# A change to a kernel

A Trainium2 kernel in raw Bass. Each change is traced through the code before it is run; then its result is given, and at the end why.

## The inputs

From the reference program:

~~~python
kernel_name = 'mk_decoder_preln_d1_seqx_r8_6e1b73'
~~~

The reference program's inputs, by name, type and shape:

~~~text
x: float32 [8, 128, 512]
ctx_4096: float32 [8, 128, 512]
itok_BxS2_0_2047: int32 [8, 128]
L0_attn_Wq_down: float32 [512, 64]
L0_attn_Wq_up: float32 [64, 512]
L0_attn_Wq_rope: float32 [512, 8192]
L0_attn_Wkv_down: float32 [512, 64]
L0_attn_Wk_up: float32 [64, 512]
L0_attn_Wv_up: float32 [64, 512]
L0_attn_Wk_rope: float32 [512, 64]
L0_attn_Wo: float32 [512, 512]
L0_xattn_Wq: float32 [512, 512]
L0_xattn_Wk: float32 [512, 128]
L0_xattn_Wv: float32 [512, 128]
L0_xattn_Wo: float32 [512, 512]
L0_ffn_gate_w: float32 [8, 512]
L0_ffn_base_w: float32 [512, 512]
L0_ffn_base_b: float32 [512]
L0_ffn_lora_A: float32 [8, 16, 512]
L0_ffn_lora_B: float32 [8, 512, 16]
~~~

## The kernel

This version passes the check below. Parts that the changes do not touch are left out, as marked.

~~~python
import math
from contextlib import ExitStack
import concourse.bass as bass
from concourse import mybir
F32 = mybir.dt.float32
F16 = mybir.dt.float16
I32 = mybir.dt.int32
ALU = mybir.AluOpType
ACT = mybir.ActivationFunctionType
AX = mybir.AxisListType
P = 128
B, S, DM = 8, 128, 512
TOK = B * S
KT = DM // P
HALF = TOK // 2
EPS = 1e-5
WS = 256.0
H, HD, RD, LAT = 128, 4, 64, 64
GH = 4
NG = H // GH
HT = H // KT
GW = GH * RD
CR = 3 * HD
CROW = RD
MROW = RD + GH * CR
MS = 16.0
ATT_SCALE = float(HD + RD) ** -0.5
VC = HD + 1
XH, NKV, XD_, THETA = 32, 8, 16, 10000.0
REP = XH // NKV
HF = XD_ // 2
XT_H = P // XD_
XS = float(XD_) ** -0.5
XVC = XD_ + 1
KW = NKV * XD_
NU = B * KT
TWO_PI = (6.28125, 0.0019340515136718750, 1.2556659146e-06)
MAGIC = 1.5 * 2 ** 23
E, R, SCALING = 8, 16, 2.0
AG = E * R + E
def build(nc, x, ctxT, pos, wdkr, wup, wvup, wqr, wo, xwq, xwkv, xwo, bw, ag, lb, bb, out):
    es = ExitStack()
    with es:
        def sem(name):
            return es.enter_context(nc.semaphore(name))
        top = [(nc.sbuf_base + 63) // 64 * 64]
        size = {F32: 4, F16: 2, I32: 4}
        def sb(name, shape, dt=F32):
            n = size[dt]
            for s in shape[1:]:
                n *= s
            at = top[0]
            top[0] = at + (n + 63) // 64 * 64
            return nc.alloc_sbuf_tensor_at(name, shape, dt, offset=at)
        xs = sb("xs", [P, B, DM])
        ident = sb("ident", [P, P])
# ... lines 57 to 63 left out
        krc = sb("krc", [P, B, NKV, XD_])
        xv = sb("xv", [P, B, NKV, XVC])
        xwo_sb = sb("xwo_sb", [P, KT, DM])
        bw_raw = sb("bw_raw", [P, KT, DM])
        ag_raw = sb("ag_raw", [P, KT, AG])
        posi = sb("posi", [P, B], I32)
        posf = sb("posf", [P, B])
        invf = sb("invf", [P, HF])
        ang = sb("ang", [P, B, HF])
        turns = sb("turns", [P, B, HF])
        red = sb("red", [P, 2, B, HF])
        sincos = sb("sincos", [P, 2, B, HF])
        cosq = sb("cosq", [P, B, HF])
        sinq = sb("sinq", [P, B, 2, HF])
        cosk = sb("cosk", [P, B, HF])
        sink = sb("sink", [P, B, 2, HF])
        mask = sb("mask", [P, XT_H])
        before = sb("before", [P, E, E])
        phase = top[0]
        XTh = sb("XTh", [P, KT, TOK], F16)
        XTl = sb("XTl", [P, KT, TOK], F16)
        Wraw = sb("Wraw", [P, 2, KT, GW])
        Wh = sb("Wh", [P, 2, KT, GW], F16)
        Wl = sb("Wl", [P, 2, KT, GW], F16)
        QC = sb("QC", [P, 2, 2, GH, HALF], F16)
        t2_at = top[0]
        QS = sb("QS", [P, 2, 2, GH, HALF], F16)
        KC = sb("KC", [P, 2, TOK], F16)
        KS = sb("KS", [P, TOK], F16)
        pr_at = top[0]
        PR = sb("PR", [P, B, GH * S])
        v_at = top[0]
        V = sb("V", [P, B, H, VC])
        Vg = sb("Vg", [P, 2, B, 32])
        os_at = top[0]
        OS = sb("OS", [P, 2, GH * S])
# ... lines 100 to 115 left out
        U = sb("U", [P, KT, TOK])
        SU = sb("SU", [P, KT, TOK])
# ... lines 118 to 125 left out
        ctx_raw = sb("ctx_raw", [P, KT, TOK])
        CTh = sb("CTh", [P, KT, TOK], F16)
        CTl = sb("CTl", [P, KT, TOK], F16)
        top[0] = phase
        lb_sb = sb("lb_sb", [P, DM])
        bias = sb("bias", [P, DM])
        Wxh = sb("Wxh", [P, KT, DM], F16)
        Wxl = sb("Wxl", [P, KT, DM], F16)
        bwh = sb("bwh", [P, KT, DM], F16)
        bwl = sb("bwl", [P, KT, DM], F16)
        agh = sb("agh", [P, KT, AG], F16)
        agl = sb("agl", [P, KT, AG], F16)
        kr = sb("kr", [P, B, NKV, REP, XD_])
        pn = sb("pn", [P, 3, 2, DM])
        Ah = sb("Ah", [P, 3, 2, KT, S], F16)
        Al = sb("Al", [P, 3, 2, KT, S], F16)
        rt = sb("rt", [P, 2, DM])
        qr = sb("qr", [P, 2, DM])
        KQ = sb("KQ", [P, 3, 2, P])
        KD = sb("KD", [P, 2, XT_H, S])
        xm = sb("xm", [P, 4, REP])
        XP = sb("XP", [P, 4, REP, S])
        XPT = sb("XPT", [P, 2, REP, S])
        rz = sb("rz", [P, XT_H])
        O2 = sb("O2", [P, 2, DM])
        O2T = sb("O2T", [P, 2, KT, S])
        lg = sb("lg", [P, E])
        ex = sb("ex", [P, E])
        mx = sb("mx", [P, 1])
        gt = sb("gt", [P, E, E])
        eq = sb("eq", [P, E, E])
        rank = sb("rank", [P, E])
        low = sb("low", [P, 2, E * R])
        lowT = sb("lowT", [P, 2, S])
        assert top[0] <= end1 - 4 * KT * TOK * 2
        PS = es.enter_context(nc.psum_tensor("PS", [P, 8, 512], F32))
        YD = nc.dram_tensor("q_content_parts", [H, CR, TOK], F16, kind="Internal").ap()
        XD = nc.dram_tensor("k_content_parts", [H, CR, TOK], F16, kind="Internal").ap()
        OD = nc.dram_tensor("head_outputs", [NG, GH * VC, GH, B, S], F32, kind="Internal").ap()
        s_x, s_wd, s_up, s_wo = sem("x_in"), sem("wd_in"), sem("up_in"), sem("wo_in")
        s_zero, s_fill, s_id = sem("zeroed"), sem("filled"), sem("ident_ready")
        s_con = sem("constants")
        s_dch, s_pch = sem("dve_chain"), sem("pool_chain")
        s_wds = sem("wd_split")
        s_c, s_ce, s_kl, s_kc = sem("c_ready"), sem("c_out"), sem("k_low"), sem("k_copied")
        s_u, s_uh, s_ul, s_uv = sem("up_ready"), sem("up_high"), sem("up_low"), sem("v_out")
        s_yx = sem("content_stored")
        s_w = [sem("w_in0"), sem("w_in1")]
        s_ws = sem("w_split")
# ... lines 175 to 185 left out
        s_wx, s_ctx, s_pos, s_ffn = sem("xw_in"), [sem(f"ctx_in{k}") for k in range(KT)], sem("pos_in"), sem("ffn_in")
        s_red, s_sc = sem("angles_ready"), sem("sincos_ready")
        s_kw, s_kvh, s_kvl = sem("kvw_in"), sem("ctx_high"), sem("ctx_low")
        s_kv, s_kvo, s_kvr, s_kx = sem("kv_ready"), sem("kv_out"), sem("k_roped"), sem("k_spread")
        s_xh, s_xl = sem("weights_high"), sem("weights_low")
        n_var = [sem(f"var_ready{n}") for n in range(3)]
        n_sd = [sem(f"rstd_ready{n}") for n in range(3)]
        n_xn = [sem(f"normed{n}") for n in range(3)]
        n_tp = [sem(f"normed_turned{n}") for n in range(3)]
        n_th = [sem(f"normed_high{n}") for n in range(3)]
        n_tl = [sem(f"normed_low{n}") for n in range(3)]
        s_xq, s_xqp, s_xqr = sem("xq_ready"), sem("xq_read"), sem("xq_roped")
        s_xt, s_kq, s_kd = sem("kq_turned"), sem("kq_out"), sem("kd_ready")
        s_s, s_xm, s_ex, s_pt, s_pe = sem("xs_ready"), sem("xmax_ready"), sem("xexp_ready"), sem("pT_ready"), sem("pT_out")
        s_xo, s_xon = sem("xo_ready"), sem("xo_out")
        s_ot, s_oT, s_o2, s_x2 = sem("oT_ready"), sem("oT_out"), sem("o2_ready"), sem("x2_ready")
        s_xb, s_lg, s_lge, s_ge = sem("bias_added"), sem("low_ready"), sem("logits_out"), sem("low_out")
        s_gx, s_gy = sem("gate_ready"), sem("gate_exp")
        s_lw, s_lt, s_lT, s_f, s_x3 = sem("low_weighted"), sem("lowT_ready"), sem("lowT_out"), sem("ffn_ready"), sem("x3_ready")
        bF = (6, 7)
        FIRST, LAST = -2 * KT, (B + 2) * KT
        bQ, bA, bB, bM, bO = (0, 1), (2, 3), (4, 5), 6, 7
        block = es.enter_context(nc.Block())
        def steps(eng, step, first, last, before, after):
            for g in before:
                step(g, g % 2)
            with eng.Fori(0, (last - first + 1) // 2) as i:
                step(2 * i + first, 1)
                step(2 * i + first + 1, 0)
            for g in after:
                step(g, g % 2)
        @block.sync
        def _(sp):
# ... lines 219 to 243 left out
            def contents(g, par):
                for j in range(GH):
                    r = CROW + CR * j
                    sp.dma_start(QC[r:r + CR, par, :, j, :], YD[bass.ds(g * GH + j, 1)].rearrange("h r k -> (h r) k")
                                 ).then_inc(s_y[par], 16)
                sp.dma_start(KC[CROW:MROW, par, :], XD[bass.ds(g * GH, GH)].rearrange("h r k -> (h r) k")
                             ).then_inc(s_y[par], 16)
            def q_again(g, par, t):
                sp.wait_ge(s_qh, 8 * g + 4 * (t + 1))
                sp.dma_start(QS[RD:P, par, t], QC[0:RD, par, t]).then_inc(s_qd[t], 16)
            def maxima(g, par, t):
                sp.wait_ge(s_me, 2 * g + t + 1)
                sp.dma_start(QC[MROW:MROW + 1, par, t], mT[:, t, :]).then_inc(s_md[t], 16)
            def outputs(g, t):
                sp.wait_ge(s_oe, 2 * g + t + 1)
                for b in range(4):
                    sp.dma_start(OD[bass.ds(g, 1), :, :, 4 * t + b, :].rearrange("a r j q -> (a r) j q"),
                                 OS[32 * b:32 * b + GH * VC, t, :]).then_inc(s_od[t], 16)
# ... lines 262 to 283 left out
            def gather(T):
                for t in range(2):
                    sp.wait_ge(s_od[t], 64 * (T + 1) * NG // KT)
                src = OD[T * NG // KT:(T + 1) * NG // KT].rearrange("g r j b q -> g r j (b q)")
                for j in range(GH):
                    rows = slice(j * P // GH, (j + 1) * P // GH)
                    sums = src[:, VC * j + HD:VC * (j + 1), j, :].to_broadcast([NG // KT, HD, TOK])
                    sp.dma_start(U[rows, T, :], src[:, VC * j:VC * j + HD, j, :]).then_inc(s_ud[T], 16)
                    sp.dma_start(SU[rows, T, :], sums).then_inc(s_ud[T], 16)
            steps(sp, step, 1, 24, [-1, 0], [])
# ... lines 294 to 300 left out
            sp.dma_start(lb_sb[:], lb).then_inc(s_ffn, 16)
            sp.dma_start(bias[:], bb.to_broadcast([P, DM])).then_inc(s_ffn, 16)
            for b in range(B):
                sp.wait_ge(s_x3, b + 1)
# ... lines 305 to 307 left out
        def _(pool):
            nc.gpsimd.memset(ident[:], 0.0).then_inc(s_pch, 1)
            pool.wait_ge(s_pch, 1)
            nc.gpsimd.affine_select(out=ident[:], in_=ident[:], compare_op=ALU.not_equal, fill=1.0,
                                    base=0, pattern=[[-1, P]], channel_multiplier=1).then_inc(s_id, 1)
            pool.wait_ge(s_id, 1)
            nc.gpsimd.memset(QC[RD:P], 0.0).then_inc(s_zero, 1)
            pool.wait_ge(s_zero, 1)
            nc.gpsimd.memset(KC[96:P], MS).then_inc(s_zero, 1)
            pool.wait_ge(s_zero, 2)
            nc.gpsimd.memset(Vg[:], 0.0).then_inc(s_zero, 1)
            nc.gpsimd.memset(power[:], -0.5)
            nc.gpsimd.memset(xv[:, :, :, XD_], 1.0)
            nc.gpsimd.memset(wscale[:], WS).then_inc(s_zero, 1)
            for i in range(HF):
                nc.gpsimd.memset(invf[:, i:i + 1], 1.0 / THETA ** (2 * i / XD_))
            nc.gpsimd.memset(before[:], 1.0)
            nc.gpsimd.memset(mask[:], 1.0).then_inc(s_con, 1)
            pool.wait_ge(s_con, 1)
            nc.gpsimd.affine_select(out=mask[:], in_=mask[:], compare_op=ALU.is_ge, fill=0.0, base=0,
                                    pattern=[[-XD_, XT_H]], channel_multiplier=1).then_inc(s_con, 1)
            nc.gpsimd.affine_select(out=before[:], in_=before[:], compare_op=ALU.is_gt, fill=0.0, base=0,
                                    pattern=[[1, E], [-1, E]], channel_multiplier=0).then_inc(s_con, 1)
            pool.wait_ge(s_con, 2)
            nc.gpsimd.affine_select(out=mask[:], in_=mask[:], compare_op=ALU.is_ge, fill=0.0, base=XD_ - 1,
                                    pattern=[[XD_, XT_H]], channel_multiplier=-1).then_inc(s_con, 1)
            pool.wait_ge(n_var[0], 1)
            nc.gpsimd.tensor_tensor(rstd[:, 0], rstd[:, 0], power[:].to_broadcast([P, B]), ALU.pow).then_inc(n_sd[0], 1)
            pool.wait_ge(s_kv, B)
            pool.wait_ge(s_kvr, B)
            nc.gpsimd.memset(V[:, :, :, HD], 1.0).then_inc(s_zero, 1)
            def split(g, par):
                if not isinstance(g, int) or g >= 2:
                    pool.wait_ge(s_q, 4 * (g - 1))
                pool.wait_ge(s_w[par], 8 * (g - par) + 16)
                scale = wscale[:].to_broadcast([P, KT, GW])
                nc.gpsimd.tensor_tensor(Wh[:, par], Wraw[:, par], scale, ALU.mult).then_inc(s_pch, 1)
                pool.wait_ge(s_pch, 2 * g + 2)
                nc.gpsimd.tensor_tensor(Wraw[:, par], Wraw[:, par], scale, ALU.mult).then_inc(s_pch, 1)
                pool.wait_ge(s_pch, 2 * g + 3)
                nc.gpsimd.tensor_tensor(Wl[:, par], Wraw[:, par], Wh[:, par], ALU.subtract).then_inc(s_ws, 1)
            def values(g, par):
                if not isinstance(g, int) or g >= 2:
                    pool.wait_ge(s_pv, 2 * (g - 1))
                nc.gpsimd.tensor_copy(
                    Vg[:, par, :, 0:GH * VC],
                    V[:].rearrange("p b h c -> p b (h c)")[:, :, bass.ds(g * (GH * VC), GH * VC)]).then_inc(s_vg, 1)
            pool.wait_ge(s_zero, 5)
            split(0, 0)
            split(1, 1)
            pool.wait_ge(s_ce, 4)
            for i in range(2):
                nc.gpsimd.tensor_copy(KC[0:RD, i, :], KS[0:RD, :]).then_inc(s_kc, 1)
            pool.wait_ge(s_uv, B)
            values(0, 0)
            def step(g, par):
                if not isinstance(g, int) or g + 2 < NG:
                    split(g + 2, par)
                if not isinstance(g, int) or g + 1 < NG:
                    values(g + 1, 1 - par)
            steps(pool, step, 1, 28, [0], [29, 30])
            pool.wait_ge(s_pv, 2 * NG)
            nc.gpsimd.tensor_copy(kr[:].rearrange("p b h r d -> p (b h) r d"),
                                  krc[:].rearrange("p b h d -> p (b h) d")[:, :, None, :].to_broadcast([P, B * NKV, REP, XD_])
                                  ).then_inc(s_kx, 1)
            def inverse(n, b):
                if 0 <= b < B:
                    pool.wait_ge(n_var[n], b + 1)
                    nc.gpsimd.tensor_tensor(rstd[:, n, b:b + 1], rstd[:, n, b:b + 1], power[:], ALU.pow).then_inc(n_sd[n], 1)
            inverse(1, 0)
            pool.wait_ge(s_ffn, 80)
            for u in range(FIRST, LAST):
                b, r = u // KT, u % KT
                if 0 <= u + 2 < NU:
                    v = u + 2
                    pool.wait_ge(s_kq, v + 1)
                    if v >= 2:
                        pool.wait_ge(s_s, 2 * (v - 1))
                    nc.gpsimd.tensor_tensor(KD[:, v % 2], KQ[:, v % 3, 0, None, :].to_broadcast([P, XT_H, S]),
                                            mask[:, :, None].to_broadcast([P, XT_H, S]), ALU.mult).then_inc(s_kd, 1)
                if r == 0 and 0 <= b + 1 < B:
                    v = b + 1
                    pool.wait_ge(s_xqp, v + 1)
                    if v >= 2:
                        pool.wait_ge(s_xt, KT * (v - 1))
                    nc.gpsimd.tensor_tensor(qr[:, v % 2], rt[:, 0], rt[:, 1], ALU.add).then_inc(s_xqr, 1)
                if r == 0 and 0 <= b - 2 < B:
                    v = b - 2
                    pool.wait_ge(n_xn[2], v + 1)
                    nc.gpsimd.tensor_tensor(xs[:, v, :], xs[:, v, :], bias[:], ALU.add).then_inc(s_xb, 1)
                if r == 3:
                    inverse(2, b - 1)
                    inverse(1, b + 3)
        @block.scalar
        def _(act):
            act.wait_ge(s_kw, 16)
            nc.scalar.activation(kvw_h[:], kvw_raw[:], ACT.Copy, scale=WS).then_inc(s_kvh, 1)
            for k in range(KT):
                act.wait_ge(s_ctx[k], 16)
                nc.scalar.activation(CTh[:, k], ctx_raw[:, k], ACT.Copy).then_inc(s_kvh, 1)
            act.wait_ge(s_red, 1)
            nc.scalar.activation(sincos[:].rearrange("p a b f -> p (a b f)"), red[:].rearrange("p a b f -> p (a b f)"),
                                 ACT.Sin).then_inc(s_sc, 1)
            act.wait_ge(s_zero, 4)
            for b in range(B):
                act.wait_ge(s_kv, b + 1)
                kv = PS[:, 4 + b % 2, :].rearrange("p (a h d) -> p a h d", h=NKV, d=XD_)
                nc.scalar.activation(krc[:, b], kv[:, 0], ACT.Copy, scale=1 / WS)
                nc.scalar.activation(xv[:, b, :, 0:XD_], kv[:, 1], ACT.Copy, scale=1 / WS).then_inc(s_kvo, 1)
            for b in range(B):
                act.wait_ge(n_tp[0], b + 1)
                nc.scalar.activation(XTh[:, :, b * S:(b + 1) * S],
                                     PS[:, b % 2, :].rearrange("p (k s) -> p k s", k=KT), ACT.Copy).then_inc(n_th[0], 1)
            act.wait_ge(s_c, 4)
            for t in range(2):
                sl = slice(t * HALF, (t + 1) * HALF)
                nc.scalar.activation(cT[:, sl], PS[:, 2 + t, :], ACT.Copy, scale=1 / WS).then_inc(s_ce, 1)
                nc.scalar.activation(KS[0:RD, sl], PS[0:RD, 4 + t, :], ACT.Copy, scale=1 / WS).then_inc(s_ce, 1)
            for u in range(16):
                act.wait_ge(s_u, u + 1)
                w, T, t = u // 8, u // 2 % 4, u % 2
                nc.scalar.activation(stg[:, 2 * w, T, t * HALF:(t + 1) * HALF], PS[:, (6, 7, 0, 1)[u % 4], :],
                                     ACT.Copy).then_inc(s_uh, 1)
            act.wait_ge(s_zero, 5)
            for b in range(B):
                act.wait_ge(s_u, 17 + b)
                nc.scalar.activation(V[:, b, :, 0:HD], PS[:, (6, 7, 0, 1)[b % 4], :].rearrange("p (h d) -> p h d", d=HD),
                                     ACT.Copy).then_inc(s_uv, 1)
            def q_high(g, par, c):
                t, p = c // 2, c % 2
                act.wait_ge(s_q, 4 * g + c + 1)
                for h in range(2):
                    nc.scalar.activation(QC[0:RD, par, t, 2 * p + h, :],
                                         PS[RD * h:RD * (h + 1), bQ[c % 2], :], ACT.Copy, scale=1 / WS).then_inc(s_qh, 1)
            def exps(g, b):
                act.wait_ge(s_b, 8 * g + b + 1)
                if not isinstance(g, int) or g >= 1:
                    act.wait_ge(s_pv, 2 * g - 1 + b // 4)
                nc.scalar.activation(PR[:, b, :], PS[:, bB[b % 2], :], ACT.Exp, scale=ATT_SCALE).then_inc(s_e, 1)
            def o_out(g, t):
                act.wait_ge(s_pv, 2 * g + t + 1)
                if not isinstance(g, int) or g >= 1:
                    act.wait_ge(s_od[t], 64 * g)
                nc.scalar.activation(OS[:, t, :], PS[:, bO, :], ACT.Copy).then_inc(s_oe, 1)
            def step(g, par):
                cur, nxt = not isinstance(g, int) or g >= 0, not isinstance(g, int) or g + 1 < NG
# ... lines 454 to 480 left out
            for h, w in ((Wxh, wx_raw), (bwh, bw_raw), (agh, ag_raw)):
                nc.scalar.activation(h[:], w[:], ACT.Copy, scale=WS).then_inc(s_xh, 1)
            def norm_high(n, b, bank, used):
                if 0 <= b < B:
                    act.wait_ge(n_tp[n], b + 1)
                    if b >= 2:
                        act.wait_ge(used, b - 1)
                    nc.scalar.activation(Ah[:, n, b % 2], PS[:, bank, :].rearrange("p (k s) -> p k s", k=KT),
                                         ACT.Copy).then_inc(n_th[n], 1)
            def exp_half(n):
                act.wait_ge(s_xm, n + 1)
                if n >= 4:
                    act.wait_ge(s_pt, n - 3)
                for j in range(REP):
                    last = nc.scalar.activation(XP[:, n % 4, j], PS[:, 2 + n % 3, j * S:(j + 1) * S], ACT.Exp,
                                                bias=xm[:, n % 4, j:j + 1])
                last.then_inc(s_ex, 1)
            for u in range(FIRST, LAST):
                b, r = u // KT, u % KT
                if 0 <= u + 2 < NU:
                    v = u + 2
                    act.wait_ge(s_xt, v + 1)
                    if v >= 3:
                        act.wait_ge(s_kd, v - 2)
                        act.wait_ge(s_s, 2 * (v - 2))
                    nc.scalar.activation(KQ[:, v % 3].rearrange("p a s -> p (a s)"), PS[:, 0, 0:2 * S], ACT.Copy).then_inc(s_kq, 1)
                if r == 1 and 0 <= b - 1 < B:
                    v = b - 1
                    act.wait_ge(s_ot, v + 1)
                    if v >= 2:
                        act.wait_ge(s_o2, v - 1)
                    nc.scalar.activation(O2T[:, v % 2], PS[:, bF[0], :].rearrange("p (k s) -> p k s", k=KT), ACT.Copy
                                         ).then_inc(s_oT, 1)
                if r == 2 and 0 <= b - 2 < B:
                    act.wait_ge(s_gx, b - 1)
                    nc.scalar.activation(ex[:], ex[:], ACT.Exp).then_inc(s_gy, 1)
                if r == 3 and 0 <= b - 2 < B:
                    v = b - 2
                    act.wait_ge(s_lt, v + 1)
                    if v >= 2:
                        act.wait_ge(s_f, v - 1)
                    nc.scalar.activation(lowT[:, v % 2], PS[:, bF[0], 0:S], ACT.Copy, scale=WS).then_inc(s_lT, 1)
                if 0 <= u + 1 < NU:
                    exp_half(2 * u + 2)
# ... lines 525 to 527 left out
                if r == 1:
                    if 0 <= b - 2 < B:
                        v = b - 2
                        act.wait_ge(s_lge, v + 1)
                        if v >= 2:
                            act.wait_ge(s_lt, v - 1)
                        nc.scalar.activation(low[:, v % 2, :], PS[:, bF[1], 0:E * R], ACT.Copy, scale=1 / WS).then_inc(s_ge, 1)
                    norm_high(1, b + 2, bF[0], s_xq)
        @block.vector
        def _(dve):
            chain = [0]
            def link(ins):
                chain[0] += 1
                ins.then_inc(s_dch, 1)
                dve.wait_ge(s_dch, chain[0])
            dve.wait_ge(s_pos, 16)
            dve.wait_ge(s_con, 4)
            link(nc.vector.tensor_copy(posf[:], posi[:]))
            link(nc.vector.tensor_tensor(ang[:], posf[:, :, None].to_broadcast([P, B, HF]),
                                         invf[:, None, :].to_broadcast([P, B, HF]), ALU.mult))
            for i, quarter in enumerate((0.0, 0.25)):
                r = red[:, i]
                link(nc.vector.tensor_scalar(turns[:], ang[:], 1 / (2 * math.pi), quarter, ALU.mult, ALU.add))
                link(nc.vector.tensor_scalar(turns[:], turns[:], MAGIC, None, ALU.add))
                link(nc.vector.tensor_scalar(turns[:], turns[:], MAGIC, None, ALU.subtract))
                src = ang[:]
                for part in TWO_PI:
                    link(nc.vector.scalar_tensor_tensor(r, turns[:], -part, src, ALU.mult, ALU.add))
                    src = r
# ... lines 557 to 561 left out
            dve.wait_ge(s_kvh, 1)
            nc.vector.scalar_tensor_tensor(kvw_l[:], kvw_raw[:], WS, kvw_h[:], ALU.mult, ALU.subtract).then_inc(s_kvl, 1)
            for k in range(KT):
                dve.wait_ge(s_kvh, k + 2)
                nc.vector.tensor_tensor(CTl[:, k], ctx_raw[:, k], CTh[:, k], ALU.subtract).then_inc(s_kvl, 1)
            dve.wait_ge(s_x, 16 * B)
            for b in range(B):
# ... lines 569 to 572 left out
            link(last)
            nc.vector.tensor_scalar(rstd[:, 0], mv[:, 0, :, 1], EPS, None, ALU.add).then_inc(n_var[0], 1)
            dve.wait_ge(n_sd[0], 1)
            for b in range(B):
                nc.vector.tensor_scalar(xn[:, b, :], xs[:, b, :], mv[:, 0, b, 0:1], rstd[:, 0, b:b + 1],
                                        ALU.subtract, ALU.mult).then_inc(n_xn[0], 1)
            dve.wait_ge(s_sc, 1)
            for co, si, f in ((cosq, sinq, XS / WS), (cosk, sink, 1.0)):
# ... lines 581 to 586 left out
            link(nc.vector.tensor_copy(wd_h[:], wd_raw[:]))
            nc.vector.tensor_tensor(wd_l[:], wd_raw[:], wd_h[:], ALU.subtract).then_inc(s_wds, 1)
            for b in range(B):
                dve.wait_ge(n_th[0], b + 1)
                sl = slice(b * S, (b + 1) * S)
                nc.vector.tensor_tensor(XTl[:, :, sl], PS[:, b % 2, :].rearrange("p (k s) -> p k s", k=KT),
                                        XTh[:, :, sl], ALU.subtract).then_inc(n_tl[0], 1)
            def rope(q, t, nh, b, co, si):
                q = q.rearrange("p (h a f) -> p h a f", a=2, f=HF)
                t = [t[:, i, :].rearrange("p (h a f) -> p h a f", a=2, f=HF) for i in range(2)]
                nc.vector.tensor_tensor(t[0], q, co[:, b, None, None, :].to_broadcast([P, nh, 2, HF]), ALU.mult)
                nc.vector.tensor_tensor(t[1][:, :, 0, :], q[:, :, 1, :], si[:, b, 0, None, :].to_broadcast([P, nh, HF]), ALU.mult)
                return nc.vector.tensor_tensor(t[1][:, :, 1, :], q[:, :, 0, :], si[:, b, 1, None, :].to_broadcast([P, nh, HF]), ALU.mult)
            for t in range(2):
                sl = slice(t * HALF, (t + 1) * HALF)
                dve.wait_ge(s_ce, 2 * t + 2)
                nc.vector.scalar_tensor_tensor(KS[RD:P, sl], PS[0:RD, 4 + t, :], 1 / WS, KS[0:RD, sl],
                                               ALU.mult, ALU.subtract).then_inc(s_kl, 1)
            for u in range(16):
                dve.wait_ge(s_uh, u + 1)
                w, T, t = u // 8, u // 2 % 4, u % 2
                sl = slice(t * HALF, (t + 1) * HALF)
                nc.vector.tensor_tensor(stg[:, 2 * w + 1, T, sl], PS[:, (6, 7, 0, 1)[u % 4], :],
                                        stg[:, 2 * w, T, sl], ALU.subtract).then_inc(s_ul, 1)
                if u % 2:
                    b = u // 2
                    dve.wait_ge(s_kvo, b + 1)
                    k = krc[:, b].rearrange("p h d -> p (h d)")
                    link(rope(k, krt, NKV, b, cosk, sink))
                    nc.vector.tensor_tensor(k, krt[:, 0], krt[:, 1], ALU.add).then_inc(s_kvr, 1)
                    dve.wait_ge(s_kvr, b + 1)
            def q_low(g, par, c):
                t, p = c // 2, c % 2
                for h in range(2):
                    dve.wait_ge(s_qh, 8 * g + 2 * c + h + 1)
                    j = 2 * p + h
                    nc.vector.scalar_tensor_tensor(QS[0:RD, par, t, j, :], PS[RD * h:RD * (h + 1), bQ[c % 2], :], 1 / WS,
                                                   QC[0:RD, par, t, j, :], ALU.mult, ALU.subtract).then_inc(s_ql, 1)
            def row_max(g, par, b):
                dve.wait_ge(s_a, 8 * g + b + 1)
                nc.vector.tensor_reduce(mneg[:, par, b // 4, :, b % 4],
                                        PS[:, bA[b % 2], :].rearrange("p (j k) -> p j k", j=GH),
                                        AX.X, ALU.max, negate=True).then_inc(s_m, 1)
            def max_out(g, t):
                dve.wait_ge(s_mt, 2 * g + t + 1)
                if not isinstance(g, int) or g >= 1:
                    dve.wait_ge(s_md[t], 16 * g)
                nc.vector.tensor_scalar(mT[:, t, :], PS[0:16, bM, 0:S], 1 / MS, None, ALU.mult).then_inc(s_me, 1)
# ... lines 635 to 653 left out
            def normalise(T, t):
                sl = slice(t * HALF, (t + 1) * HALF)
                dve.wait_ge(s_ud[T], 32 * GH)
                link(nc.vector.reciprocal(SU[:, T, sl], SU[:, T, sl]))
                nc.vector.tensor_tensor(U[:, T, sl], U[:, T, sl], SU[:, T, sl], ALU.mult).then_inc(s_un, 1)
# ... lines 659 to 668 left out
            def norm_stats(n, b):
                if 0 <= b < B:
                    link(nc.vector.bn_stats(stats[:, n, :], xs[:, b, :]))
                    link(nc.vector.bn_aggr(mv[:, n, b, :], stats[:, n, :]))
                    nc.vector.tensor_scalar(rstd[:, n, b:b + 1], mv[:, n, b, 1:2], EPS, None, ALU.add).then_inc(n_var[n], 1)
            def norm_rows(n, b):
                if 0 <= b < B:
                    dve.wait_ge(n_sd[n], b + 1)
                    if b >= 2:
                        dve.wait_ge(n_tp[n], b - 1)
                    nc.vector.tensor_scalar(pn[:, n, b % 2], xs[:, b, :], mv[:, n, b, 0:1], rstd[:, n, b:b + 1],
                                            ALU.subtract, ALU.mult).then_inc(n_xn[n], 1)
            def norm_low(n, b, bank):
                if 0 <= b < B:
                    dve.wait_ge(n_th[n], b + 1)
                    nc.vector.tensor_tensor(Al[:, n, b % 2], PS[:, bank, :].rearrange("p (k s) -> p k s", k=KT),
                                            Ah[:, n, b % 2], ALU.subtract).then_inc(n_tl[n], 1)
            def x_max(n):
                dve.wait_ge(s_s, n + 1)
                if n >= 4:
                    dve.wait_ge(s_ex, n - 3)
                nc.vector.tensor_reduce(xm[:, n % 4], PS[:, 2 + n % 3, :].rearrange("p (j k) -> p j k", j=REP),
                                        AX.X, ALU.max, negate=True).then_inc(s_xm, 1)
            def p_turned(n):
                dve.wait_ge(s_pt, n + 1)
                if n >= 2:
                    dve.wait_ge(s_xo, n - 1)
                nc.vector.tensor_copy(XPT[:, n % 2].rearrange("p j q -> p (j q)"), PS[:, 5, :]).then_inc(s_pe, 1)
            def x_outputs(u):
                b, t = u // KT, u % KT
                dve.wait_ge(s_xo, 2 * u + 2)
                if t == 0 and b >= 2:
                    dve.wait_ge(s_ot, b - 1)
                o = PS[:, 1, 0:XT_H * XVC].rearrange("p (h c) -> p h c", c=XVC)
                link(nc.vector.reciprocal(rz[:], o[:, :, XD_]))
                nc.vector.tensor_tensor(O2[:, b % 2, t * P:(t + 1) * P].rearrange("p (h d) -> p h d", d=XD_), o[:, :, 0:XD_],
                                        rz[:, :, None].to_broadcast([P, XT_H, XD_]), ALU.mult).then_inc(s_xon, 1)
                dve.wait_ge(s_xon, u + 1)
            def gate_first(b):
                dve.wait_ge(s_lg, b + 1)
                nc.vector.tensor_scalar(lg[:], PS[:, bF[1], E * R:AG], 1 / WS, None, ALU.mult).then_inc(s_lge, 1)
                dve.wait_ge(s_lge, b + 1)
                link(nc.vector.tensor_reduce(mx[:], lg[:], AX.X, ALU.max))
                nc.vector.tensor_scalar(ex[:], lg[:], mx[:], None, ALU.subtract).then_inc(s_gx, 1)
                one, other = lg[:, :, None].to_broadcast([P, E, E]), lg[:, None, :].to_broadcast([P, E, E])
                nc.vector.tensor_tensor(gt[:], other, one, ALU.is_gt)
                link(nc.vector.tensor_tensor(eq[:], other, one, ALU.is_equal))
                link(nc.vector.tensor_tensor(eq[:], eq[:], before[:], ALU.mult))
                link(nc.vector.tensor_tensor(gt[:], gt[:], eq[:], ALU.add))
                link(nc.vector.tensor_reduce(rank[:], gt[:], AX.X, ALU.add))
            def gate_last(b):
                dve.wait_ge(s_gy, b + 1)
                link(nc.vector.scalar_tensor_tensor(ex[:], rank[:], 1.5, ex[:], ALU.is_lt, ALU.mult))
                link(nc.vector.tensor_reduce(mx[:], ex[:], AX.X, ALU.add))
                link(nc.vector.reciprocal(mx[:], mx[:]))
                link(nc.vector.tensor_scalar(ex[:], ex[:], mx[:], SCALING, ALU.mult, ALU.mult))
                dve.wait_ge(s_ge, b + 1)
                l = low[:, b % 2, :].rearrange("p (e r) -> p e r", r=R)
                nc.vector.tensor_tensor(l, l, ex[:, :, None].to_broadcast([P, E, R]), ALU.mult).then_inc(s_lw, 1)
                dve.wait_ge(s_lw, b + 1)
            for b in range(B):
                dve.wait_ge(s_o1, b + 1)
                nc.vector.tensor_tensor(xs[:, b, :], xs[:, b, :], PS[:, (b + 6) % 8, :], ALU.add).then_inc(s_x1, 1)
                if b == 0:
                    dve.wait_ge(s_x1, 1)
                    norm_stats(1, 0)
            dve.wait_ge(s_x1, B)
            for u in range(FIRST, LAST):
# ... lines 737 to 739 left out
                if r == 0:
                    if 0 <= b - 3 < B:
                        v = b - 3
                        dve.wait_ge(s_f, v + 1)
                        dve.wait_ge(s_xb, v + 1)
                        nc.vector.scalar_tensor_tensor(xs[:, v, :], PS[:, bF[1], :], 1 / WS, xs[:, v, :],
                                                       ALU.mult, ALU.add).then_inc(s_x3, 1)
                    norm_rows(2, b - 2)
                    norm_rows(1, b + 2)
                    if 0 <= b + 1 < B:
                        v = b + 1
                        dve.wait_ge(s_xq, v + 1)
                        if v >= 1:
                            dve.wait_ge(s_xqr, v)
                        rope(PS[:, bF[0], :], rt, XH, v, cosq, sinq).then_inc(s_xqp, 1)
                for h in range(2):
                    if 0 <= u < NU:
                        p_turned(2 * u + h)
                    if 0 <= u + 1 < NU:
                        x_max(2 * u + 2 + h)
                if r == 0:
                    norm_low(2, b - 2, bF[1])
                if r == 1:
                    if 0 <= b - 2 < B:
                        gate_first(b - 2)
                    norm_low(1, b + 2, bF[0])
                if r == 2:
                    if 0 <= b - 2 < B:
                        gate_last(b - 2)
                    if 0 <= b - 1 < B:
                        v = b - 1
                        dve.wait_ge(s_o2, v + 1)
                        nc.vector.tensor_tensor(xs[:, v, :], xs[:, v, :], PS[:, bF[1], :], ALU.add).then_inc(s_x2, 1)
                        dve.wait_ge(s_x2, v + 1)
                if r == 3:
# ... lines 775 to 779 left out
            nc.vector.scalar_tensor_tensor(xs[:, v, :], PS[:, bF[1], :], 1 / WS, xs[:, v, :],
                                           ALU.mult, ALU.add).then_inc(s_x3, 1)
        @block.tensor
        def _(pe):
            mm = nc.tensor.matmul
            def parts(bank, xh, xl, wh, wl, c0, c1, start=True, stop=True):
                for k in range(KT):
                    for n, (xt, wt) in enumerate([(xh, wh), (xh, wl), (xl, wh)]):
                        last = mm(PS[:, bank, 0:c1 - c0], xt[:, k], wt[:, k, c0:c1],
                                  start=(start and k == 0 and n == 0), stop=(stop and k == KT - 1 and n == 2))
                return last
# ... lines 791 to 817 left out
            for u in range(24):
# ... lines 819 to 823 left out
                if u < 16:
                    w, T, t = u // 8, u // 2 % 4, u % 2
                    r = LAT * w
                    mm(PS[:, bank, :], up[r:r + LAT, T * P:(T + 1) * P], cT[r:r + LAT, t * HALF:(t + 1) * HALF],
                       start=True, stop=True).then_inc(s_u, 1)
                else:
                    b = u - 16
# ... lines 831 to 848 left out
            def rough_scores(g, par, b):
                if b == 0:
                    pe.wait_ge(s_y[par], (g - par) * 40 + 80)
                if b % 4 == 0:
                    pe.wait_ge(s_qh, 8 * g + b + 4)
                if not isinstance(g, int) or g >= 1 or b >= 2:
                    pe.wait_ge(s_m, 8 * g + b - 1)
                for j in range(GH):
                    last = mm(PS[:, bA[b % 2], j * S:(j + 1) * S], QC[0:MROW, par, b // 4, j, b % 4 * S:(b % 4 + 1) * S],
                              KC[0:MROW, par, b * S:(b + 1) * S], start=True, stop=True)
                last.then_inc(s_a, 1)
            def max_turn(g, par, t):
                pe.wait_ge(s_m, 8 * g + 4 * t + 4)
                if not isinstance(g, int) or g >= 1 or t >= 1:
                    pe.wait_ge(s_me, 2 * g + t)
                nc.tensor.transpose(PS[0:16, bM, 0:S], mneg[:, par, t].rearrange("p j b -> p (j b)"), ident[:]).then_inc(s_mt, 1)
            def scores(g, par, b):
                t = b // 4
                if b % 4 == 0:
                    pe.wait_ge(s_md[t], 16 * (g + 1))
                    pe.wait_ge(s_qd[t], 16 * (g + 1))
                    pe.wait_ge(s_ql, 8 * g + 4 * t + 4)
                if not isinstance(g, int) or g >= 1 or b >= 2:
                    pe.wait_ge(s_e, 8 * g + b - 1)
                mm(PS[:, bB[b % 2], :].rearrange("p (j q) -> p j q", j=GH), KC[0:MROW + 1, par, b * S:(b + 1) * S],
                   QC[0:MROW + 1, par, t, :, b % 4 * S:(b % 4 + 1) * S], start=True, stop=False)
                mm(PS[:, bB[b % 2], :].rearrange("p (j q) -> p j q", j=GH), KS[:, b * S:(b + 1) * S],
                   QS[:, par, t, :, b % 4 * S:(b % 4 + 1) * S], start=False, stop=True).then_inc(s_b, 1)
            def weigh(g, par, t):
                pe.wait_ge(s_e, 8 * g + 4 * t + 4)
                if t == 0:
                    pe.wait_ge(s_vg, g + 1)
                if not isinstance(g, int) or g >= 1 or t >= 1:
                    pe.wait_ge(s_oe, 2 * g + t)
                for b in range(4):
                    last = mm(PS[32 * b:32 * (b + 1), bO, :], Vg[:, par, 4 * t + b, :], PR[:, 4 * t + b, :],
                              start=True, stop=True)
                last.then_inc(s_pv, 1)
# ... lines 887 to 920 left out
            for b in range(B):
                if b % 4 == 0:
                    pe.wait_ge(s_un, 2 * (KT - 1) + b // 4 + 1)
                mm(PS[:, (b + 6) % 8, :], U[:, KT - 1, b * S:(b + 1) * S], wo_sb[:, KT - 1, :],
                   start=False, stop=True).then_inc(s_o1, 1)
            pe.wait_ge(s_x1, B)
            pe.wait_ge(s_kx, 1)
            pe.wait_ge(s_xl, 3)
            pe.wait_ge(s_ffn, 80)
            last_read = {}
            def take(bank, sem, value):
                if bank in last_read:
                    pe.wait_ge(*last_read[bank])
                last_read[bank] = (sem, value)
            def turn(u):
                b, t = u // KT, u % KT
                if u >= 1:
                    pe.wait_ge(s_kq, u)
                if t == 0:
                    pe.wait_ge(s_xqr, b + 1)
                keys = kr[:, b, 2 * t:2 * t + 2].rearrange("p h r d -> p (h r d)")
                nc.tensor.transpose(PS[:, 0, 0:P], keys, ident[:])
                nc.tensor.transpose(PS[:, 0, P:2 * P], qr[:, b % 2, t * P:(t + 1) * P], ident[:]).then_inc(s_xt, 1)
            def x_scores(n):
                u = n // 2
                pe.wait_ge(s_kd, u + 1)
                if n >= 3:
                    pe.wait_ge(s_ex, n - 2)
                mm(PS[:, 2 + n % 3, :], KQ[:, u % 3, 1], KD[:, u % 2, REP * (n % 2):REP * (n % 2 + 1), :],
                   start=True, stop=True).then_inc(s_s, 1)
            def turn_probs(n):
                pe.wait_ge(s_ex, n + 1)
                if n >= 1:
                    pe.wait_ge(s_pe, n)
                for j in range(REP):
                    last = nc.tensor.transpose(PS[:, 5, j * S:(j + 1) * S], XP[:, n % 4, j], ident[:])
                last.then_inc(s_pt, 1)
            def x_weigh(u):
                b, t = u // KT, u % KT
                if u >= 1:
                    pe.wait_ge(s_xon, u)
                for h in range(2):
                    pe.wait_ge(s_pe, 2 * u + h + 1)
                    for j in range(REP):
                        c = (h * REP + j) * XVC
                        last = mm(PS[:, 1, c:c + XVC], XPT[:, h, j], xv[:, b, 2 * t + h, :], start=True, stop=True)
                    last.then_inc(s_xo, 1)
            def norm_turn(n, b, bank):
                if 0 <= b < B:
                    pe.wait_ge(n_xn[n], b + 1)
                    take(bank, n_tl[n], b + 1)
                    for k in range(KT):
                        last = nc.tensor.transpose(PS[:, bank, k * S:(k + 1) * S], pn[:, n, b % 2, k * P:(k + 1) * P], ident[:])
                    last.then_inc(n_tp[n], 1)
            for u in range(FIRST, LAST):
                b, r = u // KT, u % KT
                if 0 <= u + 2 < NU:
                    turn(u + 2)
                if 0 <= u - 1 < NU:
                    x_weigh(u - 1)
                if r == 0 and 0 <= b + 1 < B:
                    v = b + 1
                    pe.wait_ge(n_tl[1], v + 1)
                    take(bF[0], s_xqp, v + 1)
                    parts(bF[0], Ah[:, 1, v % 2], Al[:, 1, v % 2], Wxh, Wxl, 0, DM).then_inc(s_xq, 1)
                if r == 1 and 0 <= b - 1 < B:
                    v = b - 1
# ... lines 988 to 999 left out
                if r == 3 and 0 <= b - 2 < B:
                    v = b - 2
                    pe.wait_ge(s_lw, v + 1)
                    take(bF[0], s_lT, v + 1)
                    nc.tensor.transpose(PS[:, bF[0], 0:S], low[:, v % 2, :], ident[:]).then_inc(s_lt, 1)
                    take(bF[1], s_x3, v + 1)
                    parts(bF[1], Ah[:, 2, v % 2], Al[:, 2, v % 2], bwh, bwl, 0, DM, stop=False)
# ... lines 1007 to 1020 left out
                if r == 3 and 0 <= b - 2 < B:
                    v = b - 2
                    pe.wait_ge(s_lT, v + 1)
                    mm(PS[:, bF[1], :], lowT[:, v % 2], lb_sb[:], start=False, stop=True).then_inc(s_f, 1)
def kernel(**inputs):
    import numpy as np
# ... lines 1027 to 1048 left out
    args = [nc.dram_tensor("in_" + k, v.shape, mybir.dt.from_np(v.dtype), kind="ExternalInput").ap() for k, v in arrays.items()]
    out = nc.dram_tensor("y", (B, S, DM), F32, kind="ExternalOutput").ap()
# ... lines 1051 to 1054 left out
~~~

## The check

Each version is built for the chip and then run in the instruction-level simulator with its race detector on. The run must end, and the outputs must be finite and agree with the reference within bounds. A version can fail by a data race, a semaphore race, a deadlock, NaN or inf, wrong values, a read of memory that it has not written, or a refusal by the build. The simulator fills memory that was never written with NaN and refuses most reads of bytes that still belong to an earlier tile. The race detector takes semaphore waits and drains, with what follows from them, as order. Queue order serves between TensorE's matmuls and transposes, except in the row-tile case below; on another engine it does not order a compute instruction's write after an earlier compute instruction's read, whatever the distance. It also counts as data races, when nothing orders them, two engines on one PSUM bank and 32-partition quadrant, reads included; two matmuls from different row tiles of one tiling mode into one bank and quadrant; and two Pool instructions in which different Q7 cores both read or both write the same 16 partitions, the cores being counted from each operand's start partition. A wait on an engine's compute instruction covers its earlier compute instructions. Most reads of SBUF or PSUM bytes last written under another tensor's name are refused, padding included.

## Change 1, to the kernel above

~~~diff
--- before.py
+++ after.py
@@ -33,6 +33,9 @@
 XS = float(XD_) ** -0.5
 XVC = XD_ + 1
 KW = NKV * XD_
+XROW = P // 2
+X3 = 3 * XD_
+UQ, UC = XT_H // 2, XT_H // 2 + XT_H // REP
 NU = B * KT
 TWO_PI = (6.28125, 0.0019340515136718750, 1.2556659146e-06)
 MAGIC = 1.5 * 2 ** 23
@@ -77,7 +80,6 @@
         sinq = sb("sinq", [P, B, 2, HF])
         cosk = sb("cosk", [P, B, HF])
         sink = sb("sink", [P, B, 2, HF])
-        mask = sb("mask", [P, XT_H])
         before = sb("before", [P, E, E])
         phase = top[0]
         XTh = sb("XTh", [P, KT, TOK], F16)
@@ -135,14 +137,15 @@
         bwl = sb("bwl", [P, KT, DM], F16)
         agh = sb("agh", [P, KT, AG], F16)
         agl = sb("agl", [P, KT, AG], F16)
-        kr = sb("kr", [P, B, NKV, REP, XD_])
+        id16 = sb("id16", [P, P], F16)
+        kst = sb("kst", [P, 2, NKV, 2, XROW], F16)
+        qst = sb("qst", [P, 2, XH, XROW], F16)
         pn = sb("pn", [P, 3, 2, DM])
         Ah = sb("Ah", [P, 3, 2, KT, S], F16)
         Al = sb("Al", [P, 3, 2, KT, S], F16)
         rt = sb("rt", [P, 2, DM])
-        qr = sb("qr", [P, 2, DM])
-        KQ = sb("KQ", [P, 3, 2, P])
-        KD = sb("KD", [P, 2, XT_H, S])
+        qr = sb("qr", [P, DM])
+        KQ = sb("KQ", [P, 2, UC, S], F16)
         xm = sb("xm", [P, 4, REP])
         XP = sb("XP", [P, 4, REP, S])
         XPT = sb("XPT", [P, 2, REP, S])
@@ -159,6 +162,7 @@
         lowT = sb("lowT", [P, 2, S])
         assert top[0] <= end1 - 4 * KT * TOK * 2
         PS = es.enter_context(nc.psum_tensor("PS", [P, 8, 512], F32))
+        PT16 = PS[:, 0, :].bitcast(F16)
         YD = nc.dram_tensor("q_content_parts", [H, CR, TOK], F16, kind="Internal").ap()
         XD = nc.dram_tensor("k_content_parts", [H, CR, TOK], F16, kind="Internal").ap()
         OD = nc.dram_tensor("head_outputs", [NG, GH * VC, GH, B, S], F32, kind="Internal").ap()
@@ -195,7 +199,8 @@
         n_th = [sem(f"normed_high{n}") for n in range(3)]
         n_tl = [sem(f"normed_low{n}") for n in range(3)]
         s_xq, s_xqp, s_xqr = sem("xq_ready"), sem("xq_read"), sem("xq_roped")
-        s_xt, s_kq, s_kd = sem("kq_turned"), sem("kq_out"), sem("kd_ready")
+        s_xqa, s_qst, s_kst = sem("xq_added"), sem("xq_high"), sem("xk_parts")
+        s_xt, s_kq = sem("kq_turned"), sem("kq_out")
         s_s, s_xm, s_ex, s_pt, s_pe = sem("xs_ready"), sem("xmax_ready"), sem("xexp_ready"), sem("pT_ready"), sem("pT_out")
         s_xo, s_xon = sem("xo_ready"), sem("xo_out")
         s_ot, s_oT, s_o2, s_x2 = sem("oT_ready"), sem("oT_out"), sem("o2_ready"), sem("x2_ready")
@@ -321,16 +326,10 @@
             nc.gpsimd.memset(wscale[:], WS).then_inc(s_zero, 1)
             for i in range(HF):
                 nc.gpsimd.memset(invf[:, i:i + 1], 1.0 / THETA ** (2 * i / XD_))
-            nc.gpsimd.memset(before[:], 1.0)
-            nc.gpsimd.memset(mask[:], 1.0).then_inc(s_con, 1)
+            nc.gpsimd.memset(before[:], 1.0).then_inc(s_con, 1)
             pool.wait_ge(s_con, 1)
-            nc.gpsimd.affine_select(out=mask[:], in_=mask[:], compare_op=ALU.is_ge, fill=0.0, base=0,
-                                    pattern=[[-XD_, XT_H]], channel_multiplier=1).then_inc(s_con, 1)
             nc.gpsimd.affine_select(out=before[:], in_=before[:], compare_op=ALU.is_gt, fill=0.0, base=0,
                                     pattern=[[1, E], [-1, E]], channel_multiplier=0).then_inc(s_con, 1)
-            pool.wait_ge(s_con, 2)
-            nc.gpsimd.affine_select(out=mask[:], in_=mask[:], compare_op=ALU.is_ge, fill=0.0, base=XD_ - 1,
-                                    pattern=[[XD_, XT_H]], channel_multiplier=-1).then_inc(s_con, 1)
             pool.wait_ge(n_var[0], 1)
             nc.gpsimd.tensor_tensor(rstd[:, 0], rstd[:, 0], power[:].to_broadcast([P, B]), ALU.pow).then_inc(n_sd[0], 1)
             pool.wait_ge(s_kv, B)
@@ -367,9 +366,10 @@
                     values(g + 1, 1 - par)
             steps(pool, step, 1, 28, [0], [29, 30])
             pool.wait_ge(s_pv, 2 * NG)
-            nc.gpsimd.tensor_copy(kr[:].rearrange("p b h r d -> p (b h) r d"),
-                                  krc[:].rearrange("p b h d -> p (b h) d")[:, :, None, :].to_broadcast([P, B * NKV, REP, XD_])
-                                  ).then_inc(s_kx, 1)
+            nc.gpsimd.tensor_copy(id16[:], ident[:])
+            nc.gpsimd.memset(kst[:], 0.0)
+            nc.gpsimd.memset(qst[:], 0.0).then_inc(s_kx, 1)
+            pool.wait_ge(s_kx, 1)
             def inverse(n, b):
                 if 0 <= b < B:
                     pool.wait_ge(n_var[n], b + 1)
@@ -378,19 +378,27 @@
             pool.wait_ge(s_ffn, 80)
             for u in range(FIRST, LAST):
                 b, r = u // KT, u % KT
-                if 0 <= u + 2 < NU:
-                    v = u + 2
-                    pool.wait_ge(s_kq, v + 1)
-                    if v >= 2:
-                        pool.wait_ge(s_s, 2 * (v - 1))
-                    nc.gpsimd.tensor_tensor(KD[:, v % 2], KQ[:, v % 3, 0, None, :].to_broadcast([P, XT_H, S]),
-                                            mask[:, :, None].to_broadcast([P, XT_H, S]), ALU.mult).then_inc(s_kd, 1)
                 if r == 0 and 0 <= b + 1 < B:
                     v = b + 1
-                    pool.wait_ge(s_xqp, v + 1)
                     if v >= 2:
                         pool.wait_ge(s_xt, KT * (v - 1))
-                    nc.gpsimd.tensor_tensor(qr[:, v % 2], rt[:, 0], rt[:, 1], ALU.add).then_inc(s_xqr, 1)
+                    k = krc[:, v, :, None, :].to_broadcast([P, NKV, 2, XD_])
+                    part = [kst[:, v % 2, :, :, XD_ * i:XD_ * (i + 1)] for i in range(3)]
+                    nc.gpsimd.tensor_copy(part[0], k).then_inc(s_kst, 1)
+                    nc.gpsimd.tensor_copy(part[2], k)
+                    pool.wait_ge(s_kst, 2 * v + 1)
+                    nc.gpsimd.tensor_tensor(part[1], k, part[0], ALU.subtract).then_inc(s_kst, 1)
+                    pool.wait_ge(s_xqp, v + 1)
+                    q = qr[:].rearrange("p (h d) -> p h d", d=XD_)
+                    part = [qst[:, v % 2, :, XD_ * i:XD_ * (i + 1)] for i in range(3)]
+                    nc.gpsimd.tensor_tensor(qr[:], rt[:, 0], rt[:, 1], ALU.add).then_inc(s_xqa, 1)
+                    pool.wait_ge(s_xqa, v + 1)
+                    nc.gpsimd.tensor_copy(part[0], q).then_inc(s_qst, 1)
+                    nc.gpsimd.tensor_copy(part[1], q)
+                    pool.wait_ge(s_qst, v + 1)
+                    nc.gpsimd.tensor_tensor(part[2], q, part[0], ALU.subtract).then_inc(s_xqr, 1)
+                    if v + 1 < B:
+                        pool.wait_ge(s_xqr, v + 1)
                 if r == 0 and 0 <= b - 2 < B:
                     v = b - 2
                     pool.wait_ge(n_xn[2], v + 1)
@@ -500,10 +508,9 @@
                 if 0 <= u + 2 < NU:
                     v = u + 2
                     act.wait_ge(s_xt, v + 1)
-                    if v >= 3:
-                        act.wait_ge(s_kd, v - 2)
-                        act.wait_ge(s_s, 2 * (v - 2))
-                    nc.scalar.activation(KQ[:, v % 3].rearrange("p a s -> p (a s)"), PS[:, 0, 0:2 * S], ACT.Copy).then_inc(s_kq, 1)
+                    if v >= 2:
+                        act.wait_ge(s_s, 2 * (v - 1))
+                    nc.scalar.activation(KQ[:, v % 2].rearrange("p c s -> p (c s)"), PT16[:, 0:UC * S], ACT.Copy).then_inc(s_kq, 1)
                 if r == 1 and 0 <= b - 1 < B:
                     v = b - 1
                     act.wait_ge(s_ot, v + 1)
@@ -541,7 +548,7 @@
                 ins.then_inc(s_dch, 1)
                 dve.wait_ge(s_dch, chain[0])
             dve.wait_ge(s_pos, 16)
-            dve.wait_ge(s_con, 4)
+            dve.wait_ge(s_con, 2)
             link(nc.vector.tensor_copy(posf[:], posi[:]))
             link(nc.vector.tensor_tensor(ang[:], posf[:, :, None].to_broadcast([P, B, HF]),
                                          invf[:, None, :].to_broadcast([P, B, HF]), ALU.mult))
@@ -750,7 +757,7 @@
                         v = b + 1
                         dve.wait_ge(s_xq, v + 1)
                         if v >= 1:
-                            dve.wait_ge(s_xqr, v)
+                            dve.wait_ge(s_xqa, v)
                         rope(PS[:, bF[0], :], rt, XH, v, cosq, sinq).then_inc(s_xqp, 1)
                 for h in range(2):
                     if 0 <= u < NU:
@@ -938,16 +945,23 @@
                     pe.wait_ge(s_kq, u)
                 if t == 0:
                     pe.wait_ge(s_xqr, b + 1)
-                keys = kr[:, b, 2 * t:2 * t + 2].rearrange("p h r d -> p (h r d)")
-                nc.tensor.transpose(PS[:, 0, 0:P], keys, ident[:])
-                nc.tensor.transpose(PS[:, 0, P:2 * P], qr[:, b % 2, t * P:(t + 1) * P], ident[:]).then_inc(s_xt, 1)
+                q = qst[:, b % 2].rearrange("p h r -> p (h r)")
+                k = kst[:, b % 2].rearrange("p h a r -> p (h a r)")
+                for c in range(UC):
+                    src = q[:, (t * UQ + c) * P:(t * UQ + c + 1) * P] if c < UQ else \
+                        k[:, (t * (UC - UQ) + c - UQ) * P:(t * (UC - UQ) + c - UQ + 1) * P]
+                    last = nc.tensor.transpose(PT16[:, c * S:(c + 1) * S], src, id16[:])
+                last.then_inc(s_xt, 1)
             def x_scores(n):
                 u = n // 2
-                pe.wait_ge(s_kd, u + 1)
+                pe.wait_ge(s_kq, u + 1)
                 if n >= 3:
                     pe.wait_ge(s_ex, n - 2)
-                mm(PS[:, 2 + n % 3, :], KQ[:, u % 3, 1], KD[:, u % 2, REP * (n % 2):REP * (n % 2 + 1), :],
-                   start=True, stop=True).then_inc(s_s, 1)
+                for j in range(REP):
+                    h, r = n % 2 * REP + j, XROW * (j % 2)
+                    last = mm(PS[:, 2 + n % 3, j * S:(j + 1) * S], KQ[r:r + X3, u % 2, h // 2], KQ[r:r + X3, u % 2, UQ + h // REP],
+                              start=True, stop=True)
+                last.then_inc(s_s, 1)
             def turn_probs(n):
                 pe.wait_ge(s_ex, n + 1)
                 if n >= 1:
~~~

### Trace

1. The hunks, in order.
- Constants: `XROW` = 64, `X3` = 48, `UQ` = 4, `UC` = 4 + 2 = 6 (`XT_H` = 8, `REP` = 4).
- `mask` is removed, so `phase` starts 64 bytes lower.
- `kr` and `KD` are removed; fp16 `id16`, `kst` [P,2,8,2,64] and `qst` [P,2,32,64] are added; `qr` loses its double buffer; `KQ` becomes fp16 [P,2,6,128].
- `PT16` is an fp16 view of PSUM bank 0.
- Semaphores `s_xqa`, `s_qst`, `s_kst` are added and `s_kd` is removed.
- Pool constants: `s_con` now ends at 2.
- After `s_pv`, Pool fills `id16` and zeroes `kst` and `qst`, then increments `s_kx`.
- Pool loop: splits keys and queries into fp16 high and low parts.
- ScalarE copies `PT16[:, 0:768]` into `KQ[:, v % 2]`.
- VectorE waits `s_con` ≥ 2, and waits `s_xqa` in place of `s_xqr`.
- `turn` issues six fp16 transposes; `x_scores` issues four matmuls with K = 48 into bank `2 + n % 3`.

2. Space per partition in the last phase. Removed: `kr` 16384, `KD` 8192, half of `qr` 2048, old `KQ` 3072, together 29696 bytes. Added: `id16` 256, `kst` 4096, `qst` 8192, new `KQ` 3072, together 15616 bytes. The phase shrinks, so the `assert top[0] <= end1 - ...` line is easier to meet.

3. `s_con`. The `before` memset gives 1 and the `affine_select` gives 2. VectorE waits for 2, and a wait on that instruction covers the earlier `invf` memsets. The constant matches the count.

4. First writes after the phase change. `id16`, `kst` and `qst` lie above `phase` and alias `XTh`, `XTl`, `Wraw` and later tensors. Offsets from `phase`: `lb_sb` and `bias` take 4096, four [KT,DM] fp16 weights 16384, `agh` and `agl` 1088 each, so `id16` starts at 22656, where `kr` began. `id16`, `kst` and `qst` span 12544 bytes, inside the 16384 that `kr` took. They are written after the same `pool.wait_ge(s_pv, 2 * NG)`, which guarded that range for `kr`. `pool.wait_ge(s_kx, 1)` orders the zeroing before the part writes, and `pe.wait_ge(s_kx, 1)` covers `id16`. The padding columns 48 to 63 are written by the memsets under the tensors' own names. `pn`, `Ah`, `rt` and the rest move down by 3840 bytes; their first writes follow `s_x1` or `s_o1`, which come after the attention phase. What they now alias depends partly on left-out allocations.

5. Pool loop, keys. For v = 0: `part[0]` increments `s_kst` to 1, the wait is `2 * v + 1` = 1, and the subtract gives 2. For v = 1 the copy gives 3 and the wait is 3. The increment to 2 is ordered before it by `pool.wait_ge(s_xqr, v + 1)` at the end of v = 0, which covers all earlier Pool instructions. For v = 7 the wait is 15, and `s_xt` ≥ 24 shows that the transposes of batch 5, units 20 to 23, have read slot 1. The two neighbouring copies both read `krc` with all operands starting at partition 0, so each Q7 core keeps its own 16 partitions.

6. Pool loop, queries. `qr` is written after `s_xqp` ≥ v + 1 and read after `s_xqa` ≥ v + 1. Does the next write of the single `qr` overtake the reads of the previous trip? The last reader increments `s_xqr`, and Pool waits for v + 1 before the next trip, which closes it. `rt` is read only by the add, so `dve.wait_ge(s_xqa, v)` suffices before `rope` rewrites it. The layout is keys [hi, lo, hi] and queries [hi, hi, lo], so the 48-row product is hi·hi + lo·hi + hi·lo. The query scale is already in `cosq` (`XS / WS`).

7. `turn`. For u = 0, t = 0: c = 0 to 3 take `q` columns 0 to 511, heads 0 to 7, two heads per block; c = 4, 5 take `k` columns 0 to 255, key heads 0 and 1, each held twice along `a`. For t = 3: `q` columns 1536 to 2047 and `k` columns 768 to 1023, both in range. The outputs cover 768 fp16 values, 1536 bytes of bank 0. The Trainium skill, "PSUM — Partial Sum Buffer", states that a transpose writes its input dtype and that 2-byte outputs land correctly in even, word-aligned unit-step runs; each run is 128 elements at a multiple of 256 bytes. `s_xqr` ≥ b + 1 covers the earlier `kst` writes, and `s_kq` ≥ u frees bank 0.

8. ScalarE copy. For v = 2 it waits `s_s` ≥ 2, so `x_scores(0)` and `x_scores(1)`, the readers of slot 0, have finished. For v = 31 it waits 60, which covers n = 58 and 59 of unit 29. The calls of `x_scores` sit in left-out lines 1007 to 1020, so their place against `turn` is not traced. The old Pool wait `s_s` ≥ `2 * (v - 1)` was the same count, but it now blocks ScalarE ahead of `exp_half(2 * u + 2)`. At u the copy for v = u + 2 needs scores up to n = 2u + 1, and those need `s_ex` ≥ 2u − 1, exps from earlier trips. No cycle appears in the printed lines.

9. `x_scores`, operands. For n = 0, bank 2:
- j = 0: h = 0, r = 0, partitions 0 to 47, columns 0 to 127.
- j = 1: h = 1, r = 64, partitions 64 to 111, columns 128 to 255.
- j = 2: h = 2, r = 0, columns 256 to 383.
- j = 3: h = 3, r = 64, columns 384 to 511.
The block `h // 2` and the row half `j % 2` pick the right query head; `UQ + h // REP` picks key block 4 for n even and 5 for n odd. The values are right.

10. `x_scores`, row tiles. Do these four matmuls share a row tile? The Trainium skill, "TensorE: Matmul & The Clock Gate", states that the tile's row position follows the partition where the operands start in SBUF, and that matmuls in distinct row groups run concurrently. With K = 48, j = 0 and j = 2 sit at row 0, and j = 1 and j = 3 sit at row 64, in one tiling mode. Each has M = 128, so each writes all four quadrants of bank `2 + n % 3`. The loop body holds only `mm(...)`; the waits on `s_kq` and `s_ex` precede the loop and `then_inc(s_s, 1)` follows it. Nothing separates j = 0 from j = 1. The PSUM page states that two TensorE writes from different row tiles of one tiling mode into one bank and quadrant collide, and the check does not accept queue order across row tiles. Disjoint columns give no relief, since the unit is bank by quadrant. The pair is a data race at n = 0.

11. Weighing. Steps 2 to 8 close on the printed lines, apart from the left-out aliasing and call order. A build refusal of the fp16 transpose view or of K = 48 at partition 64 is not shown by any printed rule. The conflict of step 10 arises on every schedule at the first `x_scores` call, in bank 2, before any output could be compared. The version is expected to fail with a data race between the row-0 and row-64 matmuls.

Verdict before the run: it fails with a data race (chance of passing: 8 in 100).

### Result

The version failed with a data race.

~~~text
PsumBankConflict: PSUM bank conflict (core 0): PE WRITE(PS) and the earlier PE WRITE(PS) both use PSUM bank 2, partitions 0-31, and nothing orders them: the earlier instruction is PE instruction #3657 and engine PE is only synchronized with PE instructions through #3650. PSUM collision: two Tensor Engine matmuls from different row tiles (stationary operands at SBUF partitions 0 and 64, tiling mode 64x128) write the same PSUM bank quadrant (partitions 0-127 and 0-127) without ordering. The PE array runs different row tiles of one tiling mode concurrently; on trn2 this is NRT error 1004 (PSUM_COLLISION) at 4 or more fp32 columns per matmul and silently wrong sums at 1-2 columns.
Prior Instruction I-4670 :  PE Matmult wait:S[kq_out]>=1 out=[dt.float32@PS_set+1024:[[4096, 128], [1, 128]]] in=[dt.float16@KQ_123_set+512:[[1536, 48], [1, 128]], dt.float16@KQ_123_set:[[1536, 48], [1, 128]]] start_tensor_calc=True stop_tensor_calc=True tile_size=(64, 128) tile_position=(0, 0) 
Current Instruction I-4671 :  PE Matmult out=[dt.float32@PS_set+1152:[[4096, 128], [1, 128]]] in=[dt.float16@KQ_123_set+98816:[[1536, 48], [1, 128]], dt.float16@KQ_123_set+98304:[[1536, 48], [1, 128]]] start_tensor_calc=True stop_tensor_calc=True tile_size=(64, 128) tile_position=(64, 0) 
~~~

## Trying a fix

Step 10 found this: I-4670 and I-4671 are `x_scores(0)` at j = 0 and j = 1, stationary partitions 0 and 64, both in bank 2. Each call must keep one row half; regrouping heads by parity supplies that, and `x_weigh` must follow.

~~~diff
--- before.py
+++ after.py
@@ -959,5 +959,5 @@
                     pe.wait_ge(s_ex, n - 2)
                 for j in range(REP):
-                    h, r = n % 2 * REP + j, XROW * (j % 2)
+                    h, r = 2 * j + n % 2, XROW * (n % 2)
                     last = mm(PS[:, 2 + n % 3, j * S:(j + 1) * S], KQ[r:r + X3, u % 2, h // 2], KQ[r:r + X3, u % 2, UQ + h // REP],
                               start=True, stop=True)
@@ -977,6 +977,6 @@
                     pe.wait_ge(s_pe, 2 * u + h + 1)
                     for j in range(REP):
-                        c = (h * REP + j) * XVC
-                        last = mm(PS[:, 1, c:c + XVC], XPT[:, h, j], xv[:, b, 2 * t + h, :], start=True, stop=True)
+                        c = (2 * j + h) * XVC
+                        last = mm(PS[:, 1, c:c + XVC], XPT[:, h, j], xv[:, b, 2 * t + j // 2, :], start=True, stop=True)
                     last.then_inc(s_xo, 1)
             def norm_turn(n, b, bank):
~~~

Each call now uses one row tile. A bank changes halves after three calls, where `s_ex` at n - 2 orders the earlier matmuls through `s_s` and `s_xm`. Softmax and transposes ignore head order; `x_weigh` restores it with column 2j + h and value head j // 2, and `x_outputs` waits for both halves. No count or space changes. A second fault hidden behind the race, in the aliasing or the left-out call order, remains the smaller risk. Chance of passing: 84 in 100.

The patched version passed the check.

The run confirms that one row half per call removes the collision and that the regrouped heads give right values; the patched version was not run on a chip. The patch cures the fault without an added wait. "Each call must keep one row half" is too strong: a semaphore wait between the halves would also do. Given up is the overlap of the two row tiles within a call. The two hunks were tested only together.

## Why change 1 failed

The rule is on the skill page "PSUM — Partial Sum Buffer": two TensorE writes from different row tiles of one tiling mode into one bank and quadrant collide. The earlier `x_scores` issued one full-height matmul per call, so it put no two row tiles into one bank.

A chip is expected to raise the collision too: 128 columns exceed the four at which the page reports error 1004 (not run on a chip).

The trace in hindsight. Step 10 decided it.

Step 4 is false twice. "alias `XTh`, `XTl`": those end 16384 bytes above `phase`; the range 22656 to 35200 overlaps `Wraw`, `Wh`, `Wl` and `QC`. "and the rest move down by 3840": that holds from `pn` to `qr`; relative to `phase`, `KQ` moves 5888 and `xm` onward 14080.

Steps 4 and 8 rested on left-out allocations and call order; the patched version, unchanged there, passes the check. The build accepted the fp16 transpose view and K = 48 at partition 64, which settles the doubt in step 11.

To carry over. When a change splits one matmul into several whose operands start at different SBUF partitions, list the start partition and PSUM bank of each. Two row tiles of one tiling mode writing one bank and quadrant need a semaphore wait or an explicit drain between them, even with disjoint columns. Otherwise place the writes in separate banks or quadrants, or group the work so that they share one row tile, as the patch does.
